# Input-gate tanh kept in its PSUM bank, with the gate, projection and recurrence waits recounted

A Trainium2 kernel in raw Bass, reviewed for correctness before it was run.

## The reference

~~~python
import numpy as np
import jax
import jax.numpy as jnp
def _softmax(x, axis=-1):
    return jax.nn.softmax(x, axis=axis)
def _gelu(x):
    return jax.nn.gelu(x, approximate=True)
def _silu(x):
    return jax.nn.silu(x)
def _sigmoid(x):
    return jax.nn.sigmoid(x)
def _layernorm(x, axis=-1, eps=1e-05):
    m = jnp.mean(x, axis=axis, keepdims=True)
    v = jnp.var(x, axis=axis, keepdims=True)
    return (x - m) / jnp.sqrt(v + eps)
def _scatter_add(tgt, idx, src, axis=0):
    return tgt.at[idx].add(src)
def _segment_sum(src, seg, n):
    return jax.ops.segment_sum(src, seg, n)
kernel_name = 'mk_prb_d1_jaxref_r8_05ca56'
def setup_inputs(seed: int=0):
    np.random.seed(seed)
    _w = jnp.asarray
    def _L0_attn_setup():
        import jax, jax.numpy as jnp
        import numpy as np
        EPS = 1e-06
        def _causal_depthwise_conv(x, conv_w, conv_b):
            B, L, d = x.shape
            lhs = jnp.transpose(x, (0, 2, 1))
            out = jax.lax.conv_general_dilated(lhs, conv_w, window_strides=(1,), padding=[(3, 0)], feature_group_count=d, dimension_numbers=('NCH', 'OIH', 'NCH'))
            out = out + conv_b[None, :, None]
            return jnp.transpose(out, (0, 2, 1))
        key = jax.random.key(seed)
        ks = jax.random.split(key, 8)
        B, L, d = (4, 512, 128)
        x = jax.random.normal(ks[0], (B, L, d), dtype=jnp.float32)
        conv_w = jax.random.normal(ks[1], (d, 1, 4), dtype=jnp.float32) * 0.02
        conv_b = jnp.zeros((d,), dtype=jnp.float32)
        lim = 1.0 / np.sqrt(d)
        W_r = jax.random.uniform(ks[2], (d, d), jnp.float32, -lim, lim)
        b_r = jax.random.uniform(ks[3], (d,), jnp.float32, -lim, lim)
        W_i = jax.random.uniform(ks[4], (d, d), jnp.float32, -lim, lim)
        b_i = jax.random.uniform(ks[5], (d,), jnp.float32, -lim, lim)
        log_a = jnp.full((d,), 7.5, dtype=jnp.float32)
        W_out = jax.random.uniform(ks[6], (d, d), jnp.float32, -lim, lim)
        gamma = jnp.ones((d,), dtype=jnp.float32)
        return {'x': x, 'conv_w': conv_w, 'conv_b': conv_b, 'W_r': W_r, 'b_r': b_r, 'W_i': W_i, 'b_i': b_i, 'log_a': log_a, 'W_out': W_out, 'gamma': gamma}
    _L0_attn_in = _L0_attn_setup()
    def _L0_ffn_setup():
        import math
        import jax, jax.numpy as jnp
        import numpy as np
        B, S, D, F, E = (8, 256, 128, 512, 8)
        CAPACITY_FACTOR = 1.0
        key = jax.random.key(seed)
        k1, k2, k3, k4 = jax.random.split(key, 4)
        x = jax.random.normal(k1, (B, S, D), dtype=jnp.float32)
        Wr = jax.random.normal(k2, (D, E), dtype=jnp.float32) * (1.0 / math.sqrt(D))
        W1 = jax.random.normal(k3, (E, D, F), dtype=jnp.float32) * (1.0 / math.sqrt(D))
        W2 = jax.random.normal(k4, (E, F, D), dtype=jnp.float32) * (1.0 / math.sqrt(F))
        return {'x': x, 'Wr': Wr, 'W1': W1, 'W2': W2}
    _L0_ffn_in = _L0_ffn_setup()
    _d = {'L0_attn_x': _L0_attn_in['x'], 'L0_attn_conv_w': _L0_attn_in['conv_w'], 'L0_attn_conv_b': _L0_attn_in['conv_b'], 'L0_attn_W_r': _L0_attn_in['W_r'], 'L0_attn_b_r': _L0_attn_in['b_r'], 'L0_attn_W_i': _L0_attn_in['W_i'], 'L0_attn_b_i': _L0_attn_in['b_i'], 'L0_attn_log_a': _L0_attn_in['log_a'], 'L0_attn_W_out': _L0_attn_in['W_out'], 'L0_attn_gamma': _L0_attn_in['gamma'], 'L0_ffn_Wr': _L0_ffn_in['Wr'], 'L0_ffn_W1': _L0_ffn_in['W1'], 'L0_ffn_W2': _L0_ffn_in['W2']}
    _x0 = _d['L0_attn_x']
    _d['L0_attn_x'] = jax.random.normal(jax.random.fold_in(jax.random.key(seed), 1), (16, 256, 128), dtype=_x0.dtype)
    del _x0
    return _d
def reference(L0_attn_x, L0_attn_conv_w, L0_attn_conv_b, L0_attn_W_r, L0_attn_b_r, L0_attn_W_i, L0_attn_b_i, L0_attn_log_a, L0_attn_W_out, L0_attn_gamma, L0_ffn_Wr, L0_ffn_W1, L0_ffn_W2):
    def _L0_attn_ref(x, conv_w, conv_b, W_r, b_r, W_i, b_i, log_a, W_out, gamma):
        import jax, jax.numpy as jnp
        import numpy as np
        EPS = 1e-06
        def _causal_depthwise_conv(x, conv_w, conv_b):
            B, L, d = x.shape
            lhs = jnp.transpose(x, (0, 2, 1))
            out = jax.lax.conv_general_dilated(lhs, conv_w, window_strides=(1,), padding=[(3, 0)], feature_group_count=d, dimension_numbers=('NCH', 'OIH', 'NCH'))
            out = out + conv_b[None, :, None]
            return jnp.transpose(out, (0, 2, 1))
        B, L, d = x.shape
        x_conv = _causal_depthwise_conv(x, conv_w, conv_b)
        r_t = jax.nn.sigmoid(x_conv @ W_r.T + b_r)
        i_t = jax.nn.sigmoid(x_conv @ W_i.T + b_i)
        a_base = jax.nn.sigmoid(log_a)
        a_t = a_base[None, None, :] ** (8.0 * r_t)
        inp = i_t * x_conv
        scale = jnp.sqrt(jnp.clip(1.0 - a_t * a_t, 0.0))
        def step(h, ab):
            a, b = ab
            h = a * h + b
            return (h, h)
        xs = (jnp.moveaxis(a_t, 1, 0), jnp.moveaxis(scale * inp, 1, 0))
        h0 = jnp.zeros((B, d), dtype=x.dtype)
        _, hs = jax.lax.scan(step, h0, xs)
        out = jnp.moveaxis(hs, 0, 1)
        out = out @ W_out.T
        rms = jax.lax.rsqrt(jnp.mean(out * out, axis=-1, keepdims=True) + EPS)
        return out * rms * gamma
    def _L0_ffn_ref(x, Wr, W1, W2):
        import math
        import jax, jax.numpy as jnp
        import numpy as np
        B, S, D, F, E = (8, 256, 128, 512, 8)
        CAPACITY_FACTOR = 1.0
        b, s, d = x.shape
        t = b * s
        cap = max(math.ceil(t * CAPACITY_FACTOR / E), 1)
        xf = x.reshape(t, d)
        probs = jax.nn.softmax(xf.astype(jnp.float32) @ Wr, axis=-1)
        eidx = jnp.argmax(probs, axis=-1)
        p_tok = jnp.take_along_axis(probs, eidx[:, None], axis=1)[:, 0]
        onehot = jax.nn.one_hot(eidx, E, dtype=jnp.int32)
        rank_all = jnp.cumsum(onehot, axis=0) - onehot
        rank = jnp.take_along_axis(rank_all, eidx[:, None], axis=1)[:, 0]
        keep = rank < cap
        slot = jnp.where(keep, rank, cap)
        dispatch = jnp.zeros((E, cap + 1), dtype=jnp.int32).at[eidx, slot].set(jnp.arange(t, dtype=jnp.int32))
        valid = jnp.zeros((E, cap + 1), dtype=bool).at[eidx, slot].set(keep)
        dispatch = dispatch[:, :cap]
        valid = valid[:, :cap]
        xe = xf[dispatch]
        h = jnp.maximum(jnp.einsum('ecd,edf->ecf', xe, W1), 0.0)
        ye = jnp.einsum('ecf,efd->ecd', h, W2)
        pe = p_tok[dispatch]
        ye = ye * (pe * valid.astype(ye.dtype))[:, :, None]
        y = jnp.zeros((t, d), dtype=x.dtype).at[dispatch.reshape(-1)].add(ye.reshape(E * cap, d).astype(x.dtype))
        return y.reshape(b, s, d)
    x = L0_attn_x
    xn = _layernorm(x, axis=-1)
    x = x + _L0_attn_ref(xn, L0_attn_conv_w, L0_attn_conv_b, L0_attn_W_r, L0_attn_b_r, L0_attn_W_i, L0_attn_b_i, L0_attn_log_a, L0_attn_W_out, L0_attn_gamma) + _L0_ffn_ref(xn, L0_ffn_Wr, L0_ffn_W1, L0_ffn_W2)
    return x
_drawn_inputs = setup_inputs
def setup_inputs(seed=0):
    import zlib
    import numpy as np
    out = dict(_drawn_inputs(seed))
    spreads = {'L0_attn_conv_b': (0.0, 0.1), 'L0_attn_log_a': (7.5, 0.2), 'L0_attn_gamma': (1.0, 0.2)}
    factors = {'L0_attn_W_r': 6.597, 'L0_attn_b_r': 8.0, 'L0_attn_b_i': 2.676}
    for name, (base, spread) in spreads.items():
        noise = np.random.default_rng([zlib.crc32(name.encode()), seed]).standard_normal(out[name].shape)
        drawn = base * np.exp(spread * noise) if base else spread * noise
        out[name] = jnp.asarray(drawn.astype(out[name].dtype))
    for name, factor in factors.items():
        out[name] = (out[name] * factor).astype(out[name].dtype)
    return out
~~~

## The kernel before

This version passed the check below.

Parts that the change does not touch are left out, as marked.

~~~python
from contextlib import ExitStack
import concourse.bass as bass
from concourse import mybir
F32 = mybir.dt.float32
I32 = mybir.dt.int32
F16 = mybir.dt.float16
F32R = mybir.dt.float32r
ALU = mybir.AluOpType
ACT = mybir.ActivationFunctionType
AX_X = mybir.AxisListType.X
P = 128
B, L, D = 16, 256, 128
T = B * L
E, F = 8, 512
CAP = T // E
C = 4
TC = T // C
SC = TC // L
NH = 8
HT = T // NH
NT = T // P
NP = 2
PT = NT // NP
KF = F // P
WW = F + KF * D
ST = CAP // P
NS = E * ST
TAPS = 4
RUN = 4
LN_EPS = 1e-5
RMS_EPS = 1e-6
LOGA_FLOOR = -20.0
STRIP = 32
ROUND = 1.5 * 2.0 ** 30
ROUTER = 0
WR_T, WI_T, WO_T = E, E + D, E + 2 * D
CONV_W = E + 3 * D
CONV_B, BIAS_R, BIAS_I, LOG_A = (CONV_W + TAPS + i for i in range(4))
NPAR = LOG_A + 1
def rglru_moe_kernel(nc, x, params, gamma, weights, xn_rows, y_rows, out):
# ... lines 41 to 50 left out
    with ExitStack() as ctx:
        def sb(name, shape, dt=F32):
            return ctx.enter_context(nc.sbuf_tensor(name, shape, dt))
        def psum(name):
            return ctx.enter_context(nc.psum_tensor(name, [P, 512], F32))
        def sem(name):
            return ctx.enter_context(nc.semaphore(name))
# ... lines 58 to 131 left out
        ordered = xc
        ybuf = dec
        xT = dec
        bank = [psum(f"bank{i}") for i in range(8)]
        tp = [bank[0], bank[1]]
        conv_bank = [bank[1], bank[3]]
        xn_bank = [bank[4], bank[5], bank[0]]
        centred = bank[7][:, 0:STRIP]
        gate = [bank[4], bank[5]]
        hbank = [bank[0], bank[1], bank[2]]
        xg_bank = bank[3]
# ... lines 143 to 148 left out
        IN_OBANK = (1, 2, 2, 2, 2, 2, 1, 1)
        FOLDED = {NH - 2: xg_bank, NH - 1: tb}
        SPLIT_K = ((E - 2) * KF + 2) % 3
        def tile_of(e, s):
            if e == E - 1 and s >= 1:
                return hbank[s - 1][:, 0:D]
            if e == E - 2 and s < ST // 2:
                return hbank[SPLIT_K][:, s * D:(s + 1) * D]
            return tb[:, s * D:(s + 1) * D]
        UNITS = ((0, 4), (4, 4), (8, 8), (16, 8), (24, 8))
        NU = len(UNITS)
        QUARTER = P // 4
        QT = 8
        NQ = NT // QT
# ... lines 163 to 200 left out
        counted_done = sem("counted_done")
        totals_done = sem("totals_done")
        shift_done = sem("shift_done")
        scaled_done = sem("scaled_done")
        exp_done = sem("exp_done")
        lo_done = sem("lo_done")
        hi_done = sem("hi_done")
        low_done = sem("low_done")
        table_done = sem("table_done")
        dump_done = sem("dump_done")
        idx_done = sem("idx_done")
        any_done = sem("any_done")
        any_in = sem("any_in")
        prob_done = sem("prob_done")
        conv_mm = sem("conv_mm")
        conv_act = sem("conv_act")
        conv_dve = sem("conv_dve")
        wg_hi_done = sem("wg_hi_done")
        wg_lo_done = sem("wg_lo_done")
        xc_hi_done = sem("xc_hi_done")
        xc_lo_done = sem("xc_lo_done")
        gate_mm = sem("gate_mm")
        gate_free = sem("gate_free")
        decay_done = sem("decay_done")
        square_done = sem("square_done")
        clip_done = sem("clip_done")
        scale_done = sem("scale_done")
        gated_done = sem("gated_done")
        input_done = sem("input_done")
        scan_done = sem("scan_done")
        order_done = sem("order_done")
        o_mm = sem("o_mm")
        wog_done = sem("wog_done")
        fold_mm = sem("fold_mm")
        ssq_done = sem("ssq_done")
        rms_std = sem("rms_std")
        rms_done = sem("rms_done")
        attn_done = sem("attn_done")
        sum_done = sem("sum_done")
        gather_in = [sem(f"gather_in{e}") for e in range(E)]
        w_hi_done = sem("w_hi_done")
        w_lo_done = sem("w_lo_done")
        xg_tp = sem("xg_tp")
        xg_done = sem("xg_done")
        xg_lo_done = sem("xg_lo_done")
        h_mm = sem("h_mm")
        h_done = sem("h_done")
        y_mm = sem("y_mm")
        y_done = sem("y_done")
        scattered = sem("scattered")
        y_in = [sem(f"y_in{n}") for n in range(NH)]
        weighed = sem("weighed")
        final_done = sem("final_done")
        stored = sem("stored")
        block = ctx.enter_context(nc.Block())
        ACT_TILES = (3, 7, 11, 15, 19, 22, 23, 26, 27, 28, 29, 30, 31)
        POOL_TILES = tuple(t for t in range(NT) if t not in ACT_TILES)
        PE_CONV = 2
# ... lines 259 to 263 left out
        def transposed(eng, n):
            eng.wait_ge(xT_act, n + 1)
        def convolved(eng, n):
            if n < PE_CONV:
                eng.wait_ge(conv_act, n + 1)
            else:
                eng.wait_ge(conv_dve, TAPS * (n // 2))
        LOW_STARTS = (0, 8, 16, 22, 28)
        PE_AT = {0: "gates1", 1: "gates2", 2: "gates3", 4: "project0", 5: "project2", 6: "project4",
                 7: "project6 fold6 project7 fold7"}
        PE_AFTER = {4: "project1", 5: "project3", 6: "project5"}
        ACT_AT = {0: "decay0 gates1", 1: "gates2", 2: "square2 gates3", 3: "scale0", 4: "order0 order1 scale2",
                  5: "order2 scale3 squares1 order3", 6: "order4 order5 squares3", 7: "squares6 squares7"}
        ACT_AFTER = {0: "lead2 decay1", 1: "lead3 decay2", 2: "lead4 decay3", 3: "lead5 scale1 square3", 4: "lead6 squares0",
                     5: "lead7 squares2", 6: "order6 order7 squares4 squares5"}
        DVE_AT = {0: "gated0 clip0", 1: "gated1", 2: "clip2", 4: "recur2 clip3"}
        DVE_LATE = {0: "taps3 split2", 1: "split3 clip1 gated2", 2: "gated3", 3: "recur0 recur1 gamma0",
                    4: "recur3 recur4 recur5", 5: "rows0 rows1 recur6 recur7", 6: "rows2 rows3", 7: "rows4 rows5 rows6 rows7"}
        DVE_AFTER = {}
        def stages(plan, e, names):
            for word in plan.get(e, "").split():
                stage = word.rstrip("0123456789")
                names[stage](int(word[len(stage):]))
        @block.sync
        def _(sp):
            for u, (t0, nt) in enumerate(UNITS):
                sp.dma_start(runs(x_tok, t0, nt), tile_rows(x_rows, t0, nt)).then_inc(x_in[u], 16)
            sp.wait_ge(x_in[NU - 1], 16)
            def first_weights(e):
                sp.dma_start(w_raw[:, e, :], weights[:, e * WW:(e + 1) * WW]).then_inc(w_in[e], 16)
            def clear(c):
                sp.dma_start(y_rows[c * TC:(c + 1) * TC, :].rearrange("(p j) d -> p (j d)", p=P),
                             zeros).then_inc(zero_out, 16)
            sp.wait_ge(zeroed, 1)
            clear(0)
            for u, (t0, nt) in enumerate(UNITS):
                normalised(sp, (t0 + nt) // 4 - 1)
                sp.dma_start(own_rows(xn_rows, t0, nt), tiles(xn_tok, t0, nt)).then_inc(xn_out, 16)
# ... lines 302 to 320 left out
        def _(pool):
# ... lines 322 to 351 left out
            for k in range(TAPS):
                if k == 0:
                    pool.wait_ge(ident_done, 1)
                g.tensor_scalar(diag[:, k, :], ident[:, :], par[:, CONV_W + k:CONV_W + k + 1], 0.0, ALU.mult,
                                ALU.add).then_inc(diag_done, 1)
            def inverse(q):
                cols = slice(q * QT, (q + 1) * QT)
                pool.wait_ge(stat_done, (q + 1) * QT // 2)
                g.tensor_scalar(nmr[:, cols], stats[:, cols, 1], -1.0, None, ALU.mult).then_inc(minus_done, 1)
                pool.wait_ge(minus_done, q + 1)
                pool.wait_ge(rstd_done, q + 1)
                g.tensor_tensor(nmr[:, cols], nmr[:, cols], rstd[:, cols], ALU.mult).then_inc(nmr_done, 1)
            def normalise(q):
                pool.wait_ge(nmr_done, q + 1)
                for t in range(q * QT, (q + 1) * QT):
                    if t in POOL_TILES:
                        g.tensor_scalar(xn_tok[:, t * D:(t + 1) * D], x_tok[:, t * D:(t + 1) * D], rstd[:, t:t + 1],
                                        nmr[:, t:t + 1], ALU.mult, ALU.add).then_inc(norm_pool, 1)
            inverse(0)
            normalise(0)
# ... lines 372 to 401 left out
            AHEAD = 4
# ... lines 403 to 411 left out
        def _(pe):
# ... lines 413 to 427 left out
            def router(h):
# ... lines 429 to 431 left out
                for j in range(P // STRIP):
                    n = 4 * h + j
                    last = mm(strips[h][j * STRIP:(j + 1) * STRIP, :], w_router[:, :], xT[:, n * HT:(n + 1) * HT],
                              start=True, stop=True, tile_position=(0, j * STRIP))
                last.then_inc(strips_done, 1)
# ... lines 437 to 460 left out
            def table_of(t0):
                t1 = (LOW_STARTS + (NT,))[LOW_STARTS.index(t0) + 1]
                pe.wait_ge(hi_done, t0 // PT + 1)
                pe.wait_ge(low_done, LOW_STARTS.index(t0) + 1)
                if t0 == 0:
                    pe.wait_ge(totals_done, 1)
# ... lines 467 to 472 left out
            def columns_of(n):
                normalised(pe, n)
                if n >= 3:
                    pe.wait_ge(xnT_done, n - 2)
                elif n == 2:
                    transposed(pe, NH - 2)
                for i in range(4):
# ... lines 480 to 498 left out
            columns_of(2)
            by_token(1)
            columns_of(3)
            def conv(n, first, last_tap):
                if n == 0 and first == 0:
                    pe.wait_ge(diag_done, TAPS)
                if first == 0:
                    pe.wait_ge(xnT_done, n + 1)
                    if n == 0:
                        transposed(pe, NH - 1)
                    if n == 1:
                        pe.wait_ge(lo_done, NP)
                cols = slice(n * HT, (n + 1) * HT)
                bnk = conv_bank[n % 2][:, :]
                src = xnT[:, cols].rearrange("d (s l) -> d s l", l=L)
                dst = bnk.rearrange("d (s l) -> d s l", l=L)
                for back in range(first, last_tap):
                    if back == 0:
                        ins = mm(bnk, diag[:, TAPS - 1, :], xnT[:, cols], start=True, stop=False)
                    else:
                        ins = mm(dst[:, :, back:], diag[:, TAPS - 1 - back, :], src[:, :, 0:L - back],
                                 start=False, stop=(back == TAPS - 1))
                if last_tap == TAPS:
                    ins.then_inc(conv_mm, 1)
            def gate_half(c, i):
                n = 4 * c + i
                convolved(pe, 2 * c + i % 2)
                if n >= 2:
                    pe.wait_ge(gate_free, n - 1)
                else:
                    pe.wait_ge(xnT_done, NH)
                if c == 0:
                    w = WR_T if i < 2 else WI_T
                    mm(gate[n % 2][:, :], par[:, w:w + D], xc[:, (i % 2) * HT:(i % 2 + 1) * HT],
                       start=True, stop=True).then_inc(gate_mm, 1)
                    return
                if c == 1:
                    pe.wait_ge(wg_lo_done, 1)
                pe.wait_ge(xc_lo_done, 2 * (c - 1) + i % 2 + 1)
                w = slice(0, D) if i < 2 else slice(D, 2 * D)
                half = slice((i % 2) * HT, (i % 2 + 1) * HT)
                mm(gate[n % 2][:, :], wg_hi[:, w], xc_hi[:, half], start=True, stop=False)
                mm(gate[n % 2][:, :], wg_hi[:, w], xc_lo[:, half], start=False, stop=False)
                mm(gate[n % 2][:, :], wg_lo[:, w], xc_hi[:, half], start=False, stop=True).then_inc(gate_mm, 1)
            def gates(c):
                for i in range(4):
                    gate_half(c, i)
            conv(0, 0, TAPS)
            counts(1)
            for h in range(NP):
                last = mm(counted, ones[:, :], run[:, h, :, PT - 1], start=(h == 0), stop=(h == NP - 1))
            last.then_inc(counted_done, 1)
            columns_of(4)
            table_of(0)
            table_of(8)
            columns_of(5)
# ... lines 555 to 560 left out
            def turn(e):
                pe.wait_ge(gather_in[e], 16 * ST)
                if e == 0:
                    pe.wait_ge(conv_act, PE_CONV)
                else:
                    pe.wait_ge(xg_lo_done, e)
                for i in range(ST):
# ... lines 568 to 571 left out
            def up(e):
                pe.wait_ge(xg_lo_done, e + 1)
                pe.wait_ge(w_lo_done, e + 1)
                for k in range(KF):
                    n = e * KF + k
                    if n >= 3:
                        pe.wait_ge(h_done, n - 2)
                    if e == E - 1 and n % 3 == SPLIT_K:
                        pe.wait_ge(y_done, ST * (E - 2) + ST // 2)
                    b = hbank[n % 3][:, :]
                    w = slice(k * P, (k + 1) * P)
                    mm(b, w_hi[:, e % 2, w], xg_hi[:, :], start=True, stop=False)
                    mm(b, w_hi[:, e % 2, w], xg_lo[:, :], start=False, stop=False)
                    mm(b, w_lo[:, e % 2, w], xg_hi[:, :], start=False, stop=True).then_inc(h_mm, 1)
            def down(e):
                if e == 0:
                    pe.wait_ge(idx_done, 2)
                else:
                    pe.wait_ge(y_done, ST * e)
                if e == E - 2:
                    pe.wait_ge(h_done, KF * e + 3)
                for s in range(ST):
                    for k in range(KF):
                        if s == 0:
                            pe.wait_ge(h_done, KF * e + k + 1)
                        last = mm(tile_of(e, s), h_sb[:, k * CAP + s * P:k * CAP + (s + 1) * P],
                                  w_raw[:, e, F + k * D:F + (k + 1) * D], start=(k == 0), stop=(k == KF - 1))
                    if s == ST - 1 or e == E - 1 or (e == E - 2 and s == ST // 2 - 1):
                        last.then_inc(y_mm, 1)
            def project(n):
                pe.wait_ge(order_done, n + 1)
                if n in (2, 4):
                    pe.wait_ge(scan_done, {2: 6, 4: 8}[n])
                if n >= 3:
                    pe.wait_ge(sum_done, n - 2)
                else:
                    pe.wait_ge(gate_free, 4 * C)
                    pe.wait_ge(dump_done, 1)
                for i in range(4):
                    t = 4 * n + i
                    last = mm(obank[n % 3][:, i * D:(i + 1) * D], ordered[:, t * P:(t + 1) * P],
                              par[:, WO_T:WO_T + D], start=True, stop=True)
                last.then_inc(o_mm, 1)
            def fold(n):
                pe.wait_ge(wog_done, 1)
                if n == NH - 1:
                    pe.wait_ge(y_done, ST * (E - 1) + 1)
                for i in range(4):
                    t = 4 * n + i
                    last = mm(FOLDED[n][:, i * D:(i + 1) * D], ordered[:, t * P:(t + 1) * P], wog[:, :],
                              start=True, stop=True)
                last.then_inc(fold_mm, 1)
            names = {"gates": gates, "project": project, "fold": fold}
            gate_half(0, 0)
            turn(0)
            gate_half(0, 1)
            gate_half(0, 2)
            up(0)
            gate_half(0, 3)
            for e in range(E):
                if e + 1 < E:
                    turn(e + 1)
                down(e)
                stages(PE_AT, e, names)
# ... lines 636 to 639 left out
        def _(act):
# ... lines 641 to 643 left out
            def root(q):
# ... lines 645 to 647 left out
                act.wait_ge(stat_done, (q + 1) * QT // 2)
                a(std[:, cols], stats[:, cols, 2], ACT.Sqrt, bias=eps[:, 0:1], scale=1.0 / D).then_inc(std_done, 1)
            def normalise(n):
                act.wait_ge(nmr_done, n // 2 + 1)
                for t in range(4 * n, 4 * n + 4):
                    if t in ACT_TILES:
                        a(xn_tok[:, t * D:(t + 1) * D], x_tok[:, t * D:(t + 1) * D], ACT.Identity,
                          scale=rstd[:, t:t + 1], bias=nmr[:, t:t + 1]).then_inc(norm_act, 1)
            def untile(n):
                act.wait_ge(tp_done, n + 1)
                a(xT[:, n * HT:(n + 1) * HT], tp[n % 2][:, :], ACT.Copy).then_inc(xT_act, 1)
            def keep_columns(n):
                act.wait_ge(xn_tp, n + 1)
                a(xnT[:, n * HT:(n + 1) * HT].rearrange("d (p i) -> d p i", i=RUN),
                  xn_bank[n % 3][:, :].rearrange("d (i p) -> d p i", i=RUN), ACT.Copy).then_inc(xnT_done, 1)
            def keep_logits(h):
# ... lines 664 to 691 left out
            normalise(5)
            keep_columns(2)
            normalise(6)
            normalise(7)
            act.wait_ge(counted_done, 1)
            a(totals[:, :], counted, ACT.Copy).then_inc(totals_done, 1)
            keep_columns(3)
            def lead(e):
                act.wait_ge(w_in[e], 16)
                if e >= 2:
                    act.wait_ge(h_mm, KF * (e - 1))
                a(w_hi[:, e % 2, :], w_raw[:, e, 0:F], ACT.Copy).then_inc(w_hi_done, 1)
            nc.scalar.preload_act_table_set("natural_log_exp_and_others")
            act.wait_ge(coef, 1)
            a(lna[:, 1:2], lna[:, 0:1], ACT.Exp, scale=-1.0).then_inc(lna_act, 1)
            lead(0)
            for n in range(4, NH):
                keep_columns(n)
            lead(1)
            act.wait_ge(scaled_done, 1)
            a(shifted[:, :, :], shifted[:, :, :], ACT.Exp).then_inc(exp_done, 1)
            def biased(n):
                act.wait_ge(conv_mm, n + 1)
                a(xc[:, n * HT:(n + 1) * HT], conv_bank[n % 2][:, :], ACT.Identity,
                  bias=par[:, CONV_B:CONV_B + 1]).then_inc(conv_act, 1)
            def gate_half(c, i):
                n = 4 * c + i
                dst, bias = (dec, 0) if i < 2 else (inp, 1)
                act.wait_ge(gate_mm, n + 1)
                if c == 2 and i == 2:
                    act.wait_ge(low_done, len(LOW_STARTS))
                o = c * TC + (i % 2) * HT
                a(dst[:, o:o + HT], gate[n % 2][:, :], ACT.Tanh, bias=half_b[:, bias:bias + 1],
                  scale=0.5).then_inc(gate_free, 1)
            def gates(c):
                for i in range(4):
                    gate_half(c, i)
            def square(c):
                cols = slice(c * TC, (c + 1) * TC)
                act.wait_ge(decay_done, c + 1)
                a(sca[:, cols], dec[:, cols], ACT.Square).then_inc(square_done, 1)
            def decay(c):
                cols = slice(c * TC, (c + 1) * TC)
                if c == 0:
                    act.wait_ge(coef, 6)
                    act.wait_ge(zero_out, 16 * C)
                act.wait_ge(gate_free, 4 * c + 2)
                a(dec[:, cols], dec[:, cols], ACT.Exp, bias=lna[:, 5:6], scale=lna[:, 5:6]).then_inc(decay_done, 1)
                if c < 2:
                    square(c)
            def columns(e):
                act.wait_ge(xg_tp, e + 1)
                a(xg_hi[:, :], xg_bank[:, :], ACT.Copy).then_inc(xg_done, 1)
            def relu(e):
                if e == 0:
                    act.wait_ge(any_in, 16)
                for k in range(KF):
                    n = e * KF + k
                    act.wait_ge(h_mm, n + 1)
                    a(h_sb[:, k * CAP:(k + 1) * CAP], hbank[n % 3][:, :], ACT.Relu).then_inc(h_done, 1)
            def scale(c):
                cols = slice(c * TC, (c + 1) * TC)
                act.wait_ge(clip_done, c + 1)
                a(sca[:, cols], sca[:, cols], ACT.Sqrt, bias=quarter).then_inc(scale_done, 1)
            def order(n):
                cols = slice(n * HT, (n + 1) * HT)
                act.wait_ge(scan_done, n + 1)
                a(ordered[:, cols].rearrange("d (i p) -> d p i", i=RUN),
                  hs[:, cols].rearrange("d (p i) -> d p i", i=RUN), ACT.Copy).then_inc(order_done, 1)
            def squares(n):
                act.wait_ge(o_mm, n + 1)
                for i in range(4):
                    t = 4 * n + i
                    if t >= 1:
# ... lines 766 to 768 left out
                act.wait_ge(ssq_done, 4 * (n + 1))
                a(rms[:, 4 * n:4 * n + 4], ssq[:, 4 * n:4 * n + 4], ACT.Sqrt, bias=eps[:, 1:2],
                  scale=1.0 / D).then_inc(rms_std, 1)
            act.wait_ge(coef, 5)
            a(lna[:, 4:5], lna[:, 3:4], ACT.Ln).then_inc(lna_act, 1)
# ... lines 774 to 782 left out
            gate_half(0, 3)
            names = {"gates": gates, "decay": decay, "lead": lead, "scale": scale, "squares": squares,
                     "order": order, "square": square}
            for e in range(E):
# ... lines 787 to 792 left out
            def weigh(n):
                act.wait_ge(y_in[n], 16)
                for t in range(4 * n, 4 * n + 4):
                    a(ybuf[:, t * D:(t + 1) * D], ybuf[:, t * D:(t + 1) * D], ACT.Copy,
                      scale=prob[:, t:t + 1]).then_inc(weighed, 1)
            def store(n):
                act.wait_ge(final_done, n + 1)
# ... lines 800 to 810 left out
        def _(dve):
# ... lines 812 to 819 left out
            dve.wait_ge(ident_done, 1)
            v.tensor_scalar(centre[:, :], ident[:, :], -1.0 / D, None, ALU.add).then_inc(centre_done, 1)
            dve.wait_ge(count_done, 1)
            v.tensor_copy(values[:, 3 * QUARTER:P, :],
# ... lines 824 to 840 left out
            v.tensor_scalar(lna[:, 0:1], log_a, LOGA_FLOOR, None, ALU.max).then_inc(coef, 1)
            v.tensor_scalar(lna[:, 6:7], log_a, -LOGA_FLOOR, 0.0, ALU.add, ALU.min).then_inc(coef, 1)
            v.tensor_scalar(half_b[:, :], par[:, BIAS_R:BIAS_I + 1], 0.5, None, ALU.mult).then_inc(coef, 1)
            moments(2)
            inverse(0)
# ... lines 846 to 864 left out
            def marks(h):
# ... lines 866 to 878 left out
                v.tensor_tensor_scan(run[:, h, :, :].rearrange("p e t -> p (e t)"),
                                     tmask[:, :, :].rearrange("p e t -> p (e t)"),
                                     onehot[:, h, :, :].rearrange("p e t -> p (e t)"), 0.0, ALU.mult,
                                     ALU.add).then_inc(run_done, 1)
                if h == 0:
                    dve.wait_ge(consts, 7)
                number[h] = put(v.tensor_tensor(numbered[:, h, :, :], onehot[:, h, :, :],
                                                tok_id[:, t].unsqueeze(1).to_broadcast([P, E, PT]), ALU.mult))
            def over(ap, n):
                return ap.unsqueeze(1).to_broadcast([P, n, PT])
            def ranks(h):
                t = slice(h * PT, (h + 1) * PT)
                dve.wait_ge(before_done, h + 1)
                need(put(v.tensor_tensor(picked[:, h, :, :].rearrange("p e t -> p (e t)"), before[h],
                                         onehot[:, h, :, :].rearrange("p e t -> p (e t)"), ALU.mult)))
                need(put(v.tensor_reduce(rank[:, t], picked[:, h, :, :].rearrange("p e t -> p t e"), AX_X, ALU.add)))
                need(put(v.tensor_scalar(hi16[:, t], rank[:, t], ROUND, -ROUND, ALU.add, ALU.add)))
                v.scalar_tensor_tensor(lo16[:, t], rank[:, t], P / 2 - 0.5, hi16[:, t], ALU.add,
                                       ALU.subtract).then_inc(lo_done, 1)
            def places(h):
# ... lines 899 to 902 left out
                v.tensor_tensor(hi_val[:, h, :, :, :],
                                numbered[:, h, :, :].unsqueeze(2).to_broadcast([P, E, ST, PT]),
                                in_block[:, h, :, :].unsqueeze(1).to_broadcast([P, E, ST, PT]), ALU.mult
                                ).then_inc(hi_done, 1)
                if h == 0:
                    dve.wait_ge(valued, 4)
                dve.wait_ge(lo_done, h + 1)
            def lows(t0):
                t1 = (LOW_STARTS + (NT,))[LOW_STARTS.index(t0) + 1]
                v.tensor_tensor(low_eq[:, :, t0:t1], values[:, :, t0:t1],
                                lo16[:, t0:t1].unsqueeze(1).to_broadcast([P, P, t1 - t0]),
                                ALU.is_equal).then_inc(low_done, 1)
            marks(0)
            inverse(3)
# ... lines 917 to 927 left out
            need(put(v.tensor_tensor(empty[:, :, :], slot_in[:, :].unsqueeze(1).to_broadcast([P, E, ST]),
                                     totals[:, :].unsqueeze(2).to_broadcast([P, E, ST]), ALU.is_ge)))
            need(put(v.tensor_tensor(dump[:, :, :], empty[:, :, :], spare[:, :, :], ALU.mult)))
            v.tensor_scalar(dump[:, :, :], dump[:, :, :], float(T // 2), None, ALU.add).then_inc(dump_done, 1)
            dve.wait_ge(dump_done, 1)
            dve.wait_ge(table_done, 1)
            v.tensor_scalar(idx_in[:, :], table, float(T // 2), None, ALU.add).then_inc(idx_done, 1)
            v.tensor_tensor(idx_out[:, :], table, dump[:, :, :].rearrange("p e s -> p (e s)"),
                            ALU.add).then_inc(idx_done, 1)
            for h in range(NP):
                t = slice(h * PT, (h + 1) * PT)
# ... lines 939 to 942 left out
            v.tensor_tensor(shifted[:, :, :], shifted[:, :, :], per_token(rstd[:, :], NT),
                            ALU.mult).then_inc(scaled_done, 1)
            dve.wait_ge(lna_act, 1)
            v.tensor_scalar(lna[:, 2:3], lna[:, 1:2], 1.0, None, ALU.add).then_inc(coef, 1)
            dve.wait_ge(coef, 4)
            v.reciprocal(lna[:, 3:4], lna[:, 2:3]).then_inc(coef, 1)
# ... lines 949 to 953 left out
            taps = [0]
            def convolve(first, last):
                cols = slice(first * HT, last * HT)
                src = xnT[:, cols].rearrange("d (s l) -> d s l", l=L)
                dst = xc[:, cols].rearrange("d (s l) -> d s l", l=L)
                for back in range(TAPS):
                    k = CONV_W + TAPS - 1 - back
                    if back == 0:
                        ins = v.tensor_scalar(xc[:, cols], xnT[:, cols], par[:, k:k + 1],
                                              par[:, CONV_B:CONV_B + 1], ALU.mult, ALU.add)
                    else:
                        dve.wait_ge(conv_dve, taps[0])
                        ins = v.scalar_tensor_tensor(dst[:, :, back:], src[:, :, 0:L - back], par[:, k:k + 1],
                                                     dst[:, :, back:], ALU.mult, ALU.add)
                    ins.then_inc(conv_dve, 1)
                    taps[0] += 1
            def columns_rest(e):
                dve.wait_ge(xg_done, e + 1)
                v.tensor_tensor(xg_lo[:, :], xg_bank[:, :], xg_hi[:, :].bitcast(F32),
                                ALU.subtract).then_inc(xg_lo_done, 1)
            def clip(c):
                cols = slice(c * TC, (c + 1) * TC)
                dve.wait_ge(square_done, c + 1)
                v.tensor_scalar(sca[:, cols], sca[:, cols], 1.0, -0.25, ALU.min, ALU.mult).then_inc(clip_done, 1)
            def halves(c):
                return [slice(n * HT, (n + 1) * HT) for n in (2 * c, 2 * c + 1)]
            def gated(c):
                dve.wait_ge(gate_free, 4 * c + 4)
                convolved(dve, 2 * c)
                convolved(dve, 2 * c + 1)
                for half in halves(c):
                    last = v.scalar_tensor_tensor(inp[:, half], inp[:, half], 1.0, xc[:, half], ALU.add, ALU.mult)
                last.then_inc(gated_done, 1)
            def recur(n):
                cols = slice(n * HT, (n + 1) * HT)
                given = obank[IN_OBANK[n]][:, :]
                dve.wait_ge(scale_done, n // 2 + 1)
                dve.wait_ge(gated_done, n // 2 + 1)
                if n >= 1:
                    dve.wait_ge(scan_done, n)
                if n == 6:
                    dve.wait_ge(sum_done, 2)
                v.tensor_tensor(given, inp[:, cols], sca[:, cols], ALU.mult).then_inc(input_done, 1)
                dve.wait_ge(input_done, n + 1)
                for s in range(HT // L):
                    o = n * HT + s * L
                    last = v.tensor_tensor_scan(hs[:, o:o + L], dec[:, o:o + L], given[:, s * L:(s + 1) * L], 0.0,
                                                ALU.mult, ALU.add)
                last.then_inc(scan_done, 1)
            def evict(e):
                if e < E - 2:
                    dve.wait_ge(y_mm, e + 1)
                    v.tensor_copy(gathered[:, e * ST * D:(e + 1) * ST * D], tb[:, :]).then_inc(y_done, ST)
                    return
                if e == E - 2:
                    for i in range(2):
                        t = e * ST + i * ST // 2
                        half = (hbank[SPLIT_K][:, 0:2 * D], tb[:, 2 * D:4 * D])[i]
                        dve.wait_ge(y_mm, e + 1 + i)
                        v.tensor_copy(gathered[:, t * D:(t + 2) * D], half).then_inc(y_done, ST // 2)
                    return
                for s in range(ST):
                    dve.wait_ge(y_mm, e + 2 + s)
                    t = e * ST + s
                    v.tensor_copy(gathered[:, t * D:(t + 1) * D], tile_of(e, s)).then_inc(y_done, 1)
            def rows(n):
# ... lines 1020 to 1024 left out
                if n in FOLDED:
                    dve.wait_ge(fold_mm, n - min(FOLDED) + 1)
                    for i in range(4):
                        t = 4 * n + i
                        own = x_tok[:, t * D:(t + 1) * D]
                        last = v.scalar_tensor_tensor(own, FOLDED[n][:, i * D:(i + 1) * D], rms[:, t:t + 1], own,
                                                      ALU.mult, ALU.add)
                    last.then_inc(sum_done, 1)
                    return
                for i in range(4):
                    t = 4 * n + i
                    o = obank[n % 3][:, i * D:(i + 1) * D]
                    v.scalar_tensor_tensor(o, o, rms[:, t:t + 1], gam[:, :], ALU.mult, ALU.mult).then_inc(attn_done, 1)
                dve.wait_ge(attn_done, 4 * (n + 1))
                cols = slice(4 * n * D, 4 * (n + 1) * D)
                v.tensor_tensor(x_tok[:, cols], x_tok[:, cols], obank[n % 3][:, :], ALU.add).then_inc(sum_done, 1)
            def scaled_projection(_):
                dve.wait_ge(gam_in, 16)
                v.tensor_tensor(wog[:, :], par[:, WO_T:WO_T + D], gam[:, :], ALU.mult).then_inc(wog_done, 1)
            def taps_of_chunk(c):
                convolve(2 * c, 2 * c + 2)
# ... lines 1046 to 1050 left out
            def split(c):
                convolved(dve, 2 * c + 1)
                if c >= 2:
                    dve.wait_ge(gate_mm, 4 * c)
                halves_of = [slice(i * HT, (i + 1) * HT) for i in range(2)]
                for i, half in enumerate(halves_of):
                    v.tensor_copy(xc_hi[:, half], xc[:, c * TC + i * HT:c * TC + (i + 1) * HT]).then_inc(xc_hi_done, 1)
                for i, half in enumerate(halves_of):
                    dve.wait_ge(xc_hi_done, 2 * (c - 1) + i + 1)
                    v.tensor_tensor(xc_lo[:, half], xc[:, c * TC + i * HT:c * TC + (i + 1) * HT],
                                    xc_hi[:, half].bitcast(F32), ALU.subtract).then_inc(xc_lo_done, 1)
            def probability():
                kept = put(v.tensor_scalar(keep[:, :], hi16[:, :], float(CAP), None, ALU.is_lt))
                dve.wait_ge(exp_done, 1)
                need(put(v.tensor_reduce(top[:, :], shifted[:, :, :], AX_X, ALU.add)))
                need(put(v.reciprocal(prob[:, :], top[:, :])))
                need(kept)
                v.tensor_tensor(prob[:, :], prob[:, :], keep[:, :], ALU.mult).then_inc(prob_done, 1)
                dve.wait_ge(lna_act, 2)
                v.tensor_scalar(lna[:, 5:6], lna[:, 4:5], lna[:, 6:7], 4.0, ALU.add, ALU.mult).then_inc(coef, 1)
            names = {"gated": gated, "clip": clip, "recur": recur, "rows": rows, "taps": taps_of_chunk, "split": split,
                     "gamma": scaled_projection}
# ... lines 1073 to 1104 left out
def kernel(**inputs):
# ... lines 1106 to 1122 left out
    args = [nc.dram_tensor(n, v.shape, mybir.dt.from_np(v.dtype), kind="ExternalInput").ap()
            for n, v in arrays.items()]
    xn_rows = nc.dram_tensor("xn_rows", (T, D), F32, kind="Internal").ap()
    y_rows = nc.dram_tensor("y_rows", (2 * T, D), F32, kind="Internal").ap()
    out = nc.dram_tensor("out_0", (B, L, D), F32, kind="ExternalOutput").ap()
# ... lines 1128 to 1131 left out
~~~

## The change

The tanh of the input gate no longer goes to SBUF and back. ScalarE writes it over the gate's own PSUM bank, and VectorE reads that bank when it forms `(tanh + 1) * xc` into `inp`. `gate_free` now counts only the recurrence-gate halves. The new `tanh_done` hands an input-gate half to VectorE, and `gated_done`, now counted per half, hands the bank back to TensorE.

~~~diff
--- before.py
+++ after.py
@@ -224,8 +224,9 @@
         decay_done = sem("decay_done")
         square_done = sem("square_done")
         clip_done = sem("clip_done")
         scale_done = sem("scale_done")
+        tanh_done = sem("tanh_done")
         gated_done = sem("gated_done")
         input_done = sem("input_done")
         scan_done = sem("scan_done")
         order_done = sem("order_done")
@@ -522,10 +523,12 @@
                     ins.then_inc(conv_mm, 1)
             def gate_half(c, i):
                 n = 4 * c + i
                 convolved(pe, 2 * c + i % 2)
-                if n >= 2:
-                    pe.wait_ge(gate_free, n - 1)
+                if i >= 2:
+                    pe.wait_ge(gate_free, 2 * c + i - 1)
+                elif c >= 1:
+                    pe.wait_ge(gated_done, 2 * (c - 1) + i + 1)
                 else:
                     pe.wait_ge(xnT_done, NH)
                 if c == 0:
                     w = WR_T if i < 2 else WI_T
@@ -604,9 +607,10 @@
                     pe.wait_ge(scan_done, {2: 6, 4: 8}[n])
                 if n >= 3:
                     pe.wait_ge(sum_done, n - 2)
                 else:
-                    pe.wait_ge(gate_free, 4 * C)
+                    pe.wait_ge(gate_free, 2 * C)
+                    pe.wait_ge(gated_done, 2 * C)
                     pe.wait_ge(dump_done, 1)
                 for i in range(4):
                     t = 4 * n + i
                     last = mm(obank[n % 3][:, i * D:(i + 1) * D], ordered[:, t * P:(t + 1) * P],
@@ -715,15 +719,15 @@
                 a(xc[:, n * HT:(n + 1) * HT], conv_bank[n % 2][:, :], ACT.Identity,
                   bias=par[:, CONV_B:CONV_B + 1]).then_inc(conv_act, 1)
             def gate_half(c, i):
                 n = 4 * c + i
-                dst, bias = (dec, 0) if i < 2 else (inp, 1)
                 act.wait_ge(gate_mm, n + 1)
-                if c == 2 and i == 2:
-                    act.wait_ge(low_done, len(LOW_STARTS))
-                o = c * TC + (i % 2) * HT
-                a(dst[:, o:o + HT], gate[n % 2][:, :], ACT.Tanh, bias=half_b[:, bias:bias + 1],
-                  scale=0.5).then_inc(gate_free, 1)
+                if i < 2:
+                    o = c * TC + i * HT
+                    a(dec[:, o:o + HT], gate[n % 2][:, :], ACT.Tanh, bias=half_b[:, 0:1], scale=0.5).then_inc(gate_free, 1)
+                else:
+                    a(gate[n % 2][:, :], gate[n % 2][:, :], ACT.Tanh, bias=half_b[:, 1:2],
+                      scale=0.5).then_inc(tanh_done, 1)
             def gates(c):
                 for i in range(4):
                     gate_half(c, i)
             def square(c):
@@ -734,9 +738,9 @@
                 cols = slice(c * TC, (c + 1) * TC)
                 if c == 0:
                     act.wait_ge(coef, 6)
                     act.wait_ge(zero_out, 16 * C)
-                act.wait_ge(gate_free, 4 * c + 2)
+                act.wait_ge(gate_free, 2 * c + 2)
                 a(dec[:, cols], dec[:, cols], ACT.Exp, bias=lna[:, 5:6], scale=lna[:, 5:6]).then_inc(decay_done, 1)
                 if c < 2:
                     square(c)
             def columns(e):
@@ -977,19 +981,18 @@
                 v.tensor_scalar(sca[:, cols], sca[:, cols], 1.0, -0.25, ALU.min, ALU.mult).then_inc(clip_done, 1)
             def halves(c):
                 return [slice(n * HT, (n + 1) * HT) for n in (2 * c, 2 * c + 1)]
             def gated(c):
-                dve.wait_ge(gate_free, 4 * c + 4)
-                convolved(dve, 2 * c)
-                convolved(dve, 2 * c + 1)
-                for half in halves(c):
-                    last = v.scalar_tensor_tensor(inp[:, half], inp[:, half], 1.0, xc[:, half], ALU.add, ALU.mult)
-                last.then_inc(gated_done, 1)
+                for i, half in enumerate(halves(c)):
+                    convolved(dve, 2 * c + i)
+                    dve.wait_ge(tanh_done, 2 * c + i + 1)
+                    v.scalar_tensor_tensor(inp[:, half], gate[i][:, :], 1.0, xc[:, half], ALU.add,
+                                           ALU.mult).then_inc(gated_done, 1)
             def recur(n):
                 cols = slice(n * HT, (n + 1) * HT)
                 given = obank[IN_OBANK[n]][:, :]
                 dve.wait_ge(scale_done, n // 2 + 1)
-                dve.wait_ge(gated_done, n // 2 + 1)
+                dve.wait_ge(gated_done, 2 * C)
                 if n >= 1:
                     dve.wait_ge(scan_done, n)
                 if n == 6:
                     dve.wait_ge(sum_done, 2)
~~~

## The check

The check is the build for the chip, then a run in the instruction-level simulator with its race detector on. The run must end, and the outputs must be finite and agree with the reference within bounds. The ways it can end:

A. it passes
B. a data race: two accesses to the same memory (SBUF, PSUM or DRAM) that nothing orders, a PSUM bank conflict among them
C. a semaphore race: a wait that different increments can meet, or an increment or clear that is not ordered with a wait and can change what the wait sees
D. deadlock or hang: instructions wait on each other for ever, whether the build finds the cycle, the simulator stops, or the run times out
E. NaN or inf turns up in an output or on the way
F. wrong values: finite, but they differ from the reference by more than the check allows
G. a read of memory that was never written or still holds another tile's data, or an access out of bounds
H. the build refuses the kernel: no space, an operand or instruction that the hardware rules do not allow, or a check of the builder such as low-precision accumulation
I. the chip stops the program with an error

## The review, before the run

**Gate banks, the riskiest part.** `gate = [bank[4], bank[5]]`, and half `i` of every chunk uses bank `i % 2`. Each bank goes through this cycle: PE matmul (c, i), ACT tanh to `dec`, PE matmul (c, i+2), ACT tanh in place, DVE `gated`, PE matmul (c+1, i).

- Halves 2 and 3 wait on `gate_free, 2 * c + i - 1`. ACT has made 2c+1 increments after (c, 0) and 2c+2 after (c, 1). Half 2 asks for 2c+1 and half 3 for 2c+2, so both are exact.
- Halves 0 and 1 with c >= 1 wait on `gated_done, 2 * (c - 1) + i + 1`. For c=1 that is 1 and 2; for c=3 it is 5 and 6. `gated` increments once per half, so this is the DVE read of the same bank.
- DVE waits on `tanh_done, 2 * c + i + 1` and reads `gate[i]`. ACT writes `gate[n % 2]`, and n % 2 equals i % 2, so the bank matches.
- For c=0 the thresholds are the old ones: 1 for half 2 and 2 for half 3.

No two engines can be on one gate bank at once.

**Other users of banks 4 and 5.** The earlier `xn_bank` reads are still closed by `xnT_done, NH`. The definition of `obank` is not shown, but it probably includes the gate banks. `project` for n < 3 waits on `gate_free, 2 * C` and `gated_done, 2 * C`. Those totals are 8 and 8, both reachable and both final. `recur` waits on `gated_done, 2 * C` before it writes `given`, which covers all PE, ACT and DVE use of the banks by the gates.

**`inp` and the dropped `low_done` wait.** That wait suggests chunks 2 and 3 of `inp` share bytes with a dispatch table. ACT's tanh no longer writes `inp`. DVE writes it, and DVE also ran `lows`. PE waited for all five `low_done` counts in `table_of` before the token gathers could exist. The chain PE, `gate_mm`, ACT, `tanh_done`, DVE therefore orders the table accesses too. Any other alias that the old ACT write respected precedes the new ACT tanh, and so precedes the DVE write.

**`dec`, `xc`, `ordered`.** `decay` waits on `gate_free, 2 * c + 2`, which is both recurrence halves of chunk c. `ordered` aliases `xc`. `order` waits on `scan_done`, which follows `gated_done` 8, so the `xc` reads in `gated` are finished.

**Deadlock, the place that deserves the least trust.** PE gates now depend on DVE, and the body of the DVE loop is hidden.

- `gates1` (PE, e=0) needs `gated0` in `DVE_AT[0]`. That needs tanh halves ACT finishes before its loop.
- `gates2` (e=1) needs `gated1` in `DVE_AT[1]`. That needs ACT's `gates1` from e=0. `split2` before it needs `gate_mm` 8, which is `gates1`.
- `gates3` (e=2) needs `gated2` in `DVE_LATE[1]`. It sits behind `split3` (`gate_mm` 12, `gates2`) and `clip1` (`decay1` in `ACT_AFTER[0]`).
- `recur0` in `DVE_LATE[3]` needs `gated3`, already run in `DVE_LATE[2]`.
- `turn(e + 1)` and `down(e)` precede the PE stage, so `columns_rest(e + 1)` or `evict(e)` ahead of `gated` cannot close a cycle.

A cycle would need DVE to wait, before `gated0`, for something ACT or PE does after `gates1`, such as the weight split of expert 2. `up` needs only weights e+1, so that order is unlikely. A hidden wait on the old `gate_free` total of 16 would also hang, but every visible use was recounted.

**Operands and numerics.** The banks are [P, 512] fp32 and HT is 512. The page "PSUM — Partial Sum Buffer" allows ScalarE 4-byte writes to PSUM and VectorE one PSUM tensor input. Here `gate[i]` is the only one and `xc` is SBUF. The next matmul into the bank has `start=True`, so the ACT-written data is never accumulated onto. The arithmetic is unchanged, in fp32.

**Semaphores.** In the code shown, `tanh_done` and `gate_free` are incremented only by ACT, and `gated_done` only by DVE. No count is shared between engines.

Chances: A 87%, B 4%, C 1%, D 4%, E 0.5%, F 1.5%, G 1%, H 0.5%, I 0.5%.

Forecast: A.

## The result

The version passed the check. It also gave the right result on a Trainium2 chip.

## Which parts matter

Each of these was run through the same check:

- the change without its part at lines 526 to 527 (from `if n >= 2:`) of the kernel before: deadlocked ("DeadlockException: Deadlock detected! / simulate(): machine quiescent with 19 timeline(s) still parked — deadlock: /   core 0 I-1261: parked on SemWait { wait: SyncWait { sync_type: semaphore, id: 170, ant_name: Some("gate_mm"), wait_mode: sem_ge_imm, wait_value: Some(5), wait_reg: None }, receive_overhead_ns: 8 }")
- the change without its part at lines 719 to 725 (from `dst, bias = (dec, 0) if i < 2 else (inp, 1)`) of the kernel before: deadlocked ("DeadlockException: Deadlock detected! / simulate(): machine quiescent with 14 timeline(s) still parked — deadlock: /   core 0 I-1261: parked on SemWait { wait: SyncWait { sync_type: semaphore, id: 170, ant_name: Some("gate_mm"), wait_mode: sem_ge_imm, wait_value: Some(5), wait_reg: None }, receive_overhead_ns: 8 }")
- the change without its part at lines 981 to 991 (from `dve.wait_ge(gate_free, 4 * c + 4)`) of the kernel before: deadlocked ("DeadlockException: Deadlock detected! / simulate(): machine quiescent with 13 timeline(s) still parked — deadlock: /   core 0 I-1261: parked on SemWait { wait: SyncWait { sync_type: semaphore, id: 170, ant_name: Some("gate_mm"), wait_mode: sem_ge_imm, wait_value: Some(5), wait_reg: None }, receive_overhead_ns: 8 }")

## Why

The move of the input-gate tanh into PSUM holds because each new hand-over of a gate bank has its own counted wait, and the counts were changed on all three engines together.

**Cycle of a gate bank.** Half `i` of every chunk uses bank `i % 2`. For each bank, PE's half 0 or 1 is drained by ACT into `dec`. PE's half 2 or 3 then fills the bank, ACT rewrites it in place, and DVE reads it.
- `pe.wait_ge(gate_free, 2 * c + i - 1)` orders the second fill after ACT's first drain. For c=1 the values are 3 for half 2 and 4 for half 3, and ACT reaches exactly those counts after (1, 0) and (1, 1).
- `pe.wait_ge(gated_done, 2 * (c - 1) + i + 1)` orders the next chunk's fill after DVE's read. For c=1 the values are 1 and 2.
- `dve.wait_ge(tanh_done, 2 * c + i + 1)` orders DVE's read after ACT's in-place write.

A value one lower in the `gated_done` wait would let PE refill a bank that DVE may still be reading (not run). On the chip that is a PSUM collision, which the Trainium skill's "PSUM — Partial Sum Buffer" says is neither arbitrated nor stalled.

**Why the parts need each other.** In all three runs with a part left out, the printed waiter is on `gate_mm` 5. In the code shown only ACT's `act.wait_ge(gate_mm, n + 1)` at n=4, half (1, 0), asks for 5. ACT's wait comes before its own (1, 0) increment. PE's (1, 0) wait comes before the matmul that raises `gate_mm` to 5.
- Old PE waits: PE asks for `gate_free` 3. Chunk 0 now gives 2, and the third increment is ACT's (1, 0) tanh, which sits behind `gate_mm` 5. PE and ACT wait for each other.
- Old ACT body: nothing increments `tanh_done`. DVE stops at `tanh_done` 1 in `gated0`, so PE never sees `gated_done` 1 and ACT never sees `gate_mm` 5.
- Old DVE body: `gated0` asks for `gate_free` 4 and chunk 0 gives 2. `gated_done` stays 0, PE stops before (1, 0), and ACT waits behind it.

That last run also put back the old wait in `recur`, so the new one was never tested alone.

**Counts not tested alone.** With the old threshold, `decay1` would ask for `gate_free` 6. By the stage tables, ACT raises counts 5 and 6 only in `gates2`, one trip later, so ACT would wait on itself. The old `project` wait asks for 16 where the total is now 8. Neither was run.

**Recurrence and projection.** `recur` writes `obank[IN_OBANK[n]]`. If those banks include the gate banks, the wait for `gated_done` 2 * C = 8 keeps the write behind the last `gated` read. The definition of `obank` is left out above, so the need for all 8 rests on inference; the read of `inp[:, cols]` alone calls for n + 1, more than the old `n // 2 + 1` from n = 1 on.

**The dropped `low_done` wait.** ACT's tanh no longer writes `inp`. DVE writes it after PE's `table_of` waits, of which only `table_of(0)` and `table_of(8)` are printed, through `gate_mm` and `tanh_done`. Which memory `inp` shares is left out above; the race detector found nothing there.

**Numerics.** The expression is still `(tanh + 1) * xc` in fp32. `gate[i]` is the instruction's only PSUM tensor input, and the next fill starts with `start=True`.

The evidence does not settle whether the `low_done` wait was ever needed, nor whether the change saves time.

## On a chip

A simulator pass leaves open how the in-place ScalarE rewrite of a PSUM bank and the three-engine hand-over behave under real timing; here a run on a Trainium2 chip also gave the right result. The collision risk rests on the Trainium skill's "PSUM — Partial Sum Buffer" page and the hand-over on the code; nothing shown covers timings beyond the runs made.

## The review in hindsight

The review forecast A, and the version passed. The deciding step was following each gate bank through its whole cycle and putting numbers on every wait, for example "Half 2 asks for 2c+1 and half 3 for 2c+2, so both are exact."

It also chose the right place to distrust. It named deadlock, because "PE gates now depend on DVE", and walked `gates1`, `gates2` and `gates3` against the stage tables. All three runs with a part left out stop in deadlock at PE's `gates1`. With the old ACT or DVE body it is the first link the review listed, `gates1` needing `gated0`; with the old PE waits it is PE asking for `gate_free` 3.

Its claims about `obank` and about what `inp` shares were marked as probable rather than read, which fits what is visible.

## What to carry to other kernels

When a semaphore's increments are split or made finer, recompute every wait on it on every engine with real numbers. Each of the three parts left out here turned the change into a deadlock at the first half of the second chunk.

When a result stays in a PSUM bank for one more engine, the bank's next writer must wait for that last reader, not for the engine that used to drain it. Then walk the new dependency through each engine's program order to see that it closes no cycle.
